# Weight staging reworked: raw weights loaded over the low-part buffers, high parts staged through PSUM, first-tile gathers and fills rearranged

A Trainium2 kernel in raw Bass, reviewed for correctness before it was run.

## The reference

~~~python
import numpy as np
import jax
import jax.numpy as jnp
def _softmax(x, axis=-1):
    return jax.nn.softmax(x, axis=axis)
def _gelu(x):
    return jax.nn.gelu(x, approximate=True)
def _silu(x):
    return jax.nn.silu(x)
def _sigmoid(x):
    return jax.nn.sigmoid(x)
def _layernorm(x, axis=-1, eps=1e-05):
    m = jnp.mean(x, axis=axis, keepdims=True)
    v = jnp.var(x, axis=axis, keepdims=True)
    return (x - m) / jnp.sqrt(v + eps)
def _scatter_add(tgt, idx, src, axis=0):
    return tgt.at[idx].add(src)
def _segment_sum(src, seg, n):
    return jax.ops.segment_sum(src, seg, n)
kernel_name = 'mk_rec_standalone_d1_rec_r8_72999e'
def setup_inputs(seed: int=0):
    np.random.seed(seed)
    _w = jnp.asarray
    def _rec_inputs():
        import jax
        import jax.numpy as jnp
        _rk = jax.random.key(seed)
        r_ids = jnp.stack([jax.random.randint(jax.random.fold_in(jax.random.fold_in(_rk, 1), 0), (2048,), 449, 999945, jnp.int32), jax.random.randint(jax.random.fold_in(jax.random.fold_in(_rk, 1), 1), (2048,), 18, 999839, jnp.int32), jax.random.randint(jax.random.fold_in(jax.random.fold_in(_rk, 1), 2), (2048,), 611, 999903, jnp.int32), jax.random.randint(jax.random.fold_in(jax.random.fold_in(_rk, 1), 3), (2048,), 200, 999716, jnp.int32), jax.random.randint(jax.random.fold_in(jax.random.fold_in(_rk, 1), 4), (2048,), 1, 999701, jnp.int32), jax.random.randint(jax.random.fold_in(jax.random.fold_in(_rk, 1), 5), (2048,), 64, 999919, jnp.int32), jax.random.randint(jax.random.fold_in(jax.random.fold_in(_rk, 1), 6), (2048,), 28, 999409, jnp.int32), jax.random.randint(jax.random.fold_in(jax.random.fold_in(_rk, 1), 7), (2048,), 49, 999881, jnp.int32), jax.random.randint(jax.random.fold_in(jax.random.fold_in(_rk, 1), 8), (2048,), 81, 999921, jnp.int32), jax.random.randint(jax.random.fold_in(jax.random.fold_in(_rk, 1), 9), (2048,), 341, 999959, jnp.int32), jax.random.randint(jax.random.fold_in(jax.random.fold_in(_rk, 1), 10), (2048,), 145, 999885, jnp.int32), jax.random.randint(jax.random.fold_in(jax.random.fold_in(_rk, 1), 11), (2048,), 1564, 999830, jnp.int32), jax.random.randint(jax.random.fold_in(jax.random.fold_in(_rk, 1), 12), (2048,), 427, 999549, jnp.int32), jax.random.randint(jax.random.fold_in(jax.random.fold_in(_rk, 1), 13), (2048,), 331, 999050, jnp.int32), jax.random.randint(jax.random.fold_in(jax.random.fold_in(_rk, 1), 14), (2048,), 3, 999906, jnp.int32), jax.random.randint(jax.random.fold_in(jax.random.fold_in(_rk, 1), 15), (2048,), 62, 999689, jnp.int32), jax.random.randint(jax.random.fold_in(jax.random.fold_in(_rk, 1), 16), (2048,), 30, 999653, jnp.int32), jax.random.randint(jax.random.fold_in(jax.random.fold_in(_rk, 1), 17), (2048,), 574, 999883, jnp.int32), jax.random.randint(jax.random.fold_in(jax.random.fold_in(_rk, 1), 18), (2048,), 275, 999449, jnp.int32), jax.random.randint(jax.random.fold_in(jax.random.fold_in(_rk, 1), 19), (2048,), 6, 999437, jnp.int32), jax.random.randint(jax.random.fold_in(jax.random.fold_in(_rk, 1), 20), (2048,), 171, 999767, jnp.int32), jax.random.randint(jax.random.fold_in(jax.random.fold_in(_rk, 1), 21), (2048,), 782, 999991, jnp.int32), jax.random.randint(jax.random.fold_in(jax.random.fold_in(_rk, 1), 22), (2048,), 11, 999726, jnp.int32), jax.random.randint(jax.random.fold_in(jax.random.fold_in(_rk, 1), 23), (2048,), 276, 999500, jnp.int32), jax.random.randint(jax.random.fold_in(jax.random.fold_in(_rk, 1), 24), (2048,), 29, 999909, jnp.int32), jax.random.randint(jax.random.fold_in(jax.random.fold_in(_rk, 1), 25), (2048,), 42, 124982, jnp.int32)], axis=1)
        return r_ids
    r_ids = _rec_inputs()
    def _L0_rec_setup():
        import jax, jax.numpy as jnp
        import numpy as np
        B, F, E, H = (512, 26, 64, 125000)
        D = F * E
        key = jax.random.key(seed)
        ks = jax.random.split(key, 12)
        s = 0.02
        return {'ids': jax.random.randint(ks[0], (B, F), 0, H), 'emb': jax.random.normal(ks[1], (H, E), jnp.float32) * s, 'cross_w': jax.random.normal(ks[2], (3, D), jnp.float32) * s, 'cross_b': jnp.zeros((3, D), jnp.float32), 'w1': jax.random.normal(ks[3], (D, 1024), jnp.float32) * s, 'b1': jnp.zeros((1024,), jnp.float32), 'w2': jax.random.normal(ks[4], (1024, 512), jnp.float32) * s, 'b2': jnp.zeros((512,), jnp.float32), 'w3': jax.random.normal(ks[5], (512, 256), jnp.float32) * s, 'b3': jnp.zeros((256,), jnp.float32), 'out_w': jax.random.normal(ks[6], (D + 256, 1), jnp.float32) * s, 'out_b': jnp.zeros((), jnp.float32)}
    _L0_rec_all = _L0_rec_setup()
    _L0_rec_in = {k: v for k, v in _L0_rec_all.items() if k in ('emb', 'cross_w', 'cross_b', 'w1', 'b1', 'w2', 'b2', 'w3', 'b3', 'out_w', 'out_b')}
    del _L0_rec_all
    return {'r_ids': r_ids, 'L0_rec_emb': _L0_rec_in['emb'], 'L0_rec_cross_w': _L0_rec_in['cross_w'], 'L0_rec_cross_b': _L0_rec_in['cross_b'], 'L0_rec_w1': _L0_rec_in['w1'], 'L0_rec_b1': _L0_rec_in['b1'], 'L0_rec_w2': _L0_rec_in['w2'], 'L0_rec_b2': _L0_rec_in['b2'], 'L0_rec_w3': _L0_rec_in['w3'], 'L0_rec_b3': _L0_rec_in['b3'], 'L0_rec_out_w': _L0_rec_in['out_w'], 'L0_rec_out_b': _L0_rec_in['out_b']}
def reference(r_ids, L0_rec_emb, L0_rec_cross_w, L0_rec_cross_b, L0_rec_w1, L0_rec_b1, L0_rec_w2, L0_rec_b2, L0_rec_w3, L0_rec_b3, L0_rec_out_w, L0_rec_out_b):
    import jax
    import jax.numpy as jnp
    def _L0_rec_ref(ids, emb, cross_w, cross_b, w1, b1, w2, b2, w3, b3, out_w, out_b):
        import jax, jax.numpy as jnp
        import numpy as np
        B, F, E, H = (512, 26, 64, 125000)
        D = F * E
        x0 = emb[ids].reshape(ids.shape[0], -1)
        x = x0
        for i in range(cross_w.shape[0]):
            s = x @ cross_w[i]
            x = x0 * s[:, None] + cross_b[i] + x
        h = jax.nn.relu(x0 @ w1 + b1)
        h = jax.nn.relu(h @ w2 + b2)
        h = jax.nn.relu(h @ w3 + b3)
        logit = jnp.concatenate([x, h], axis=1) @ out_w + out_b
        return jax.nn.sigmoid(logit)
    y = _L0_rec_ref(r_ids, L0_rec_emb, L0_rec_cross_w, L0_rec_cross_b, L0_rec_w1, L0_rec_b1, L0_rec_w2, L0_rec_b2, L0_rec_w3, L0_rec_b3, L0_rec_out_w, L0_rec_out_b)
    return y
_drawn_inputs = setup_inputs
def setup_inputs(seed=0):
    import zlib
    import numpy as np
    out = dict(_drawn_inputs(seed))
    spreads = {'L0_rec_cross_b': (0.0, 0.8),
     'L0_rec_b1': (0.0, 0.8),
     'L0_rec_b2': (0.0, 0.8),
     'L0_rec_b3': (0.0, 0.494)}
    factors = {'L0_rec_emb': 8.0,
     'L0_rec_cross_w': 8.0,
     'L0_rec_w1': 8.0,
     'L0_rec_w2': 8.0,
     'L0_rec_w3': 8.0}
    for name, (base, spread) in spreads.items():
        noise = np.random.default_rng([zlib.crc32(name.encode()), seed]).standard_normal(out[name].shape)
        drawn = base * np.exp(spread * noise) if base else spread * noise
        out[name] = jnp.asarray(drawn.astype(out[name].dtype))
    for name, factor in factors.items():
        out[name] = (out[name] * factor).astype(out[name].dtype)
    return out
~~~

## The kernel before

This version passed the check below.

~~~python
import concourse.bass as bass
from concourse import mybir
from contextlib import ExitStack
def dcn_ranker_kernel(nc, r_ids, emb, cross_w, cross_b, w1, b1, w2, b2, w3, b3, out_w, out_b, out):
    F32 = mybir.dt.float32
    F32R = mybir.dt.float32r
    I32 = mybir.dt.int32
    ALU = mybir.AluOpType
    ACT = mybir.ActivationFunctionType
    P = 128
    B, F = r_ids.shape
    H, E = emb.shape
    D = F * E
    N1, N2, N3 = w1.shape[1], w2.shape[1], w3.shape[1]
    CROSS = cross_w.shape[0]
    TILES = B // P
    K1, K2, K3 = D // P, N1 // P, N2 // P
    VECS = CROSS + 1
    W1C = N1 + VECS
    FPK = P // E
    SIZES = [4, 4, 3, 2]
    NG = len(SIZES)
    GROUPS = [list(range(sum(SIZES[:g]), sum(SIZES[:g + 1]))) for g in range(NG)]
    assert sum(SIZES) == K1
    LAST_SIZES = [4, 4, 2, 1, 1, 1]
    LAST_GROUPS = [list(range(sum(LAST_SIZES[:g]), sum(LAST_SIZES[:g + 1]))) for g in range(len(LAST_SIZES))]
    assert sum(LAST_SIZES) == K1
    def groups(t):
        return LAST_GROUPS if t == TILES - 1 else GROUPS
    FIRST = GROUPS[0][-1] * FPK + FPK
    FINAL = LAST_GROUPS[3][0] * FPK
    assert FIRST % 8 == 0
    def checked(t, f):
        if t == 0 and f < FIRST:
            return False
        return f % 8 == 1 or t == TILES - 1 and f >= FINAL
    def fields(ks):
        return range(ks[0] * FPK, (ks[-1] + 1) * FPK)
    cut = -(-W1C // 3)
    cut += cut % 2
    PIECES = [(0, cut), (cut, W1C - (W1C - cut) // 2), (W1C - (W1C - cut) // 2, W1C)]
    assert all((b - a) % 2 == 0 and 256 <= b - a <= 512 for a, b in PIECES)
    HB = N1 // P // 2
    assert N1 % P == 0 and N2 == 4 * P and N3 <= 512 and NG % 2 == 0 and HB * P <= 512
    STAGE = N1
    W2K, W3K = STAGE // N2, STAGE // N3
    LOADS = [("w1", k, 1) for k in range(K1)]
    LOADS += [("w2", k, W2K) for k in range(0, K2, W2K)]
    LOADS += [("w3", k, W3K) for k in range(0, K3, W3K)]
    SLOTS = 4
    W2_SPLIT = K1 + K2 // W2K
    FREED = [8, 9]
    SLOT = [n % SLOTS if n <= FREED[1] else 2 + n % 2 for n in range(len(LOADS))]
    BEFORE = [max((m for m in range(n) if SLOT[m] == SLOT[n]), default=None) for n in range(len(LOADS))]
    USE = [sum(SLOT[m] == SLOT[n] for m in range(n + 1)) for n in range(len(LOADS))]
    SPLITS = [range(0, 6), range(6, 10), range(10, 13), range(13, len(LOADS))]
    assert GROUPS[1][-1] * P + P == STAGE and FREED == [max(n for n in range(len(LOADS)) if SLOT[n] == i) for i in range(2)]
    assert all(GROUPS[g][-1] < SPLITS[g].stop for g in range(NG))
    ctx = ExitStack()
    with ctx:
        def sb(name, shape, dt=F32):
            return ctx.enter_context(nc.sbuf_tensor(name, shape, dt))
        def pb(name):
            return ctx.enter_context(nc.psum_tensor(name, [P, 512], F32))
        def sem(name):
            return ctx.enter_context(nc.semaphore(name))
        w1_hi, w1_lo = sb("w1_hi", [P, K1, W1C], F32R), sb("w1_lo", [P, K1, W1C], F32R)
        w2_hi, w2_lo = sb("w2_hi", [P, K2, N2], F32R), sb("w2_lo", [P, K2, N2], F32R)
        w3_hi, w3_lo = sb("w3_hi", [P, K3, N3], F32R), sb("w3_lo", [P, K3, N3], F32R)
        stage = sb("stage", [P, SLOTS, STAGE])
        h1, h2, h3 = stage[:, 2, :], stage[:, 3, 0:N2], stage[:, 3, N2:N2 + N3]
        b1_rows, b2_rows, b3_rows = sb("b1_rows", [P, N1]), sb("b2_rows", [P, N2]), sb("b3_rows", [P, N3])
        out_w_rows = sb("out_w_rows", [P, N3])
        out_b_rows = sb("out_b_rows", [P, 1])
        x_raw = sb("x_raw", [P, D])
        assert 2 * STAGE >= D
        x_buf = [x_raw[:, :], stage[:, 0:2, :].rearrange("p s c -> p (s c)")]
        xT_hi, xT_lo = sb("xT_hi", [P, K1, P], F32R), sb("xT_lo", [P, K1, P], F32R)
        h1T_hi, h1T_lo = sb("h1T_hi", [P, K2, P], F32R), sb("h1T_lo", [P, K2, P], F32R)
        h2T_hi, h2T_lo = sb("h2T_hi", [P, K3, P], F32R), sb("h2T_lo", [P, K3, P], F32R)
        end_row = sb("end_row", [P, E])
        ids = sb("ids", [P, TILES * F], I32)
        idx = sb("idx", [P, TILES * F], I32)
        assert 2 * TILES * F <= N1
        clamped, wrap = b1_rows[:, 0:TILES * F], b1_rows[:, TILES * F:2 * TILES * F]
        VR = (2 * CROSS + 1) * K1
        vec_rows = sb("vec_rows", [VR, P])
        vec_cols = sb("vec_cols", [P, VR])
        identity = sb("identity", [P, P])
        ones = sb("ones", [P, P])
        bias_sums = sb("bias_sums", [P, CROSS, K1])
        products = sb("products", [P, K1])
        sums, partials = sb("sums", [P, CROSS]), sb("partials", [P, CROSS])
        consts = sb("consts", [P, CROSS])
        dots = sb("dots", [P, TILES, VECS])
        h3_dots = sb("h3_dots", [P, TILES])
        scale = sb("scale", [P, TILES])
        term = sb("term", [P, TILES])
        logits = sb("logits", [P, TILES])
        result = sb("result", [P, TILES])
        table = sb("table", [P, 1])
        l1_bank = [pb(f"l1_bank{i}") for i in range(3)]
        l2_bank = pb("l2_bank")
        x_bank = [pb(f"x_bank{i}") for i in range(2)]
        h_bank = [pb(f"h_bank{i}") for i in range(2)]
        l3_bank = h_bank[1]
        H1_LAST = [h_bank[0], x_bank[0], h_bank[1], x_bank[1]]
        QB = K2 // len(H1_LAST)
        NH = N2 // 2
        L2_LAST, H2_LAST = [l2_bank, l1_bank[0]], [h_bank[0], x_bank[0]]
        ids_loaded = sem("ids_loaded")
        end_row_loaded = sem("end_row_loaded")
        buf_filled = [sem(f"buf_filled{b}") for b in range(2)]
        vecs_loaded = sem("vecs_loaded")
        rows_loaded = sem("rows_loaded")
        stage_loaded = [sem(f"stage_loaded{i}") for i in range(SLOTS)]
        hi_split = sem("hi_split")
        weights_split = sem("weights_split")
        identity_set = sem("identity_set")
        ones_set = sem("ones_set")
        vecs_transposed = sem("vecs_transposed")
        vec_cols_ready = sem("vec_cols_ready")
        cross_hi_ready = sem("cross_hi_ready")
        cross_ready = sem("cross_ready")
        partials_ready = sem("partials_ready")
        consts_summed = sem("consts_summed")
        consts_ready = sem("consts_ready")
        gathered = [[sem(f"gathered{b}_{g}") for g in range(NG)] for b in range(2)]
        gathered_last = [sem(f"gathered_last{g}") for g in range(len(LAST_GROUPS))]
        idx_ready = sem("idx_ready")
        x_transposed = sem("x_transposed")
        xT_hi_ready = sem("xT_hi_ready")
        xT_ready = sem("xT_ready")
        l1_done = sem("l1_done")
        h1_ready = sem("h1_ready")
        dots_ready = sem("dots_ready")
        h1_transposed = sem("h1_transposed")
        h1T_hi_ready = sem("h1T_hi_ready")
        h1T_ready = sem("h1T_ready")
        l2_done = sem("l2_done")
        h2_ready = sem("h2_ready")
        h2_transposed = sem("h2_transposed")
        h2T_hi_ready = sem("h2T_hi_ready")
        h2T_ready = sem("h2T_ready")
        l3_done = sem("l3_done")
        h3_ready = sem("h3_ready")
        h3_read = sem("h3_read")
        chained = sem("chained")
        logits_ready = sem("logits_ready")
        result_ready = sem("result_ready")
        stored = sem("stored")
        block = ctx.enter_context(nc.Block())
        @block.sync
        def _(sync):
            sync.dma_start(ids[:, :], r_ids.rearrange("(p t) f -> p (t f)", p=P)).then_inc(ids_loaded, 16)
            for n, (name, k, m) in enumerate(LOADS):
                if BEFORE[n] is not None:
                    sync.wait_ge(weights_split, BEFORE[n] + 1)
                src = {"w1": w1, "w2": w2, "w3": w3}[name][k * P:(k + m) * P, :]
                dst = stage[:, SLOT[n], :]
                if m > 1:
                    src = src.rearrange("(m p) c -> p m c", m=m)
                    dst = dst.rearrange("p (m c) -> p m c", m=m)
                sync.dma_start(dst, src).then_inc(stage_loaded[SLOT[n]], 16)
                if n == K1 - 1:
                    sync.wait_ge(idx_ready, 2)
                    for rows, vec in ((b1_rows, b1), (b2_rows, b2), (b3_rows, b3), (out_w_rows, out_w[D:D + N3, 0]), (out_b_rows, out_b)):
                        sync.dma_start(rows[:, :], vec.rearrange("(o n) -> o n", o=1).broadcast_to([P, rows.shape[1]])).then_inc(rows_loaded, 16)
            sync.wait_ge(result_ready, 1)
            sync.dma_start(out[:, 0].rearrange("(p t) -> p t", p=P), result[:, :]).then_inc(stored, 16)
            sync.wait_ge(stored, 16)
        @block.gpsimd
        def _(pool):
            pool.memset(identity[:, :], 0.0).then_inc(identity_set, 1)
            pool.wait_ge(identity_set, 1)
            pool.affine_select(out=identity[:, :], in_=identity[:, :], compare_op=ALU.not_equal, fill=1.0,
                               base=0, pattern=[[-1, P]], channel_multiplier=1).then_inc(identity_set, 1)
            pool.memset(ones[:, :], 1.0).then_inc(ones_set, 1)
            last_id = pool.to_reg(H - 1)
            for t in range(TILES):
                for g, ks in enumerate(groups(t)):
                    if t == 0:
                        pool.wait_ge(idx_ready, 1 if g == 0 else 2)
                    if t > 0 or g > 0:
                        pool.wait_ge(buf_filled[t % 2], NG * (t // 2) + g + t % 2)
                    landed = gathered_last[g] if t == TILES - 1 else gathered[t % 2][g]
                    for f in fields(ks):
                        dst = x_buf[t % 2][:, f * E:(f + 1) * E]
                        rows = bass.IndirectOffsetOnAxis(ap=idx[:, t * F + f:t * F + f + 1], axis=0)
                        if checked(t, f):
                            pool.indirect_dma_start(out=dst, out_offset=None, in_=emb, in_offset=rows,
                                                    bounds_check=last_id, oob_is_err=False).then_inc(landed, 16)
                        else:
                            pool.indirect_dma_start(out=dst, out_offset=None, in_=emb, in_offset=rows).then_inc(landed, 16)
        @block.scalar
        def _(act):
            act.dma_start(vec_rows[0:CROSS * K1, :], cross_w.rearrange("v (k p) -> (v k) p", p=P)).then_inc(vecs_loaded, 16)
            act.dma_start(vec_rows[CROSS * K1:VECS * K1, :],
                          out_w[0:D, 0].rearrange("(k p) -> k p", p=P)).then_inc(vecs_loaded, 16)
            act.dma_start(vec_rows[VECS * K1:VR, :], cross_b.rearrange("v (k p) -> (v k) p", p=P)).then_inc(vecs_loaded, 16)
            act.dma_start(end_row[:, :], emb[H - 1:H, :].broadcast_to([P, E])).then_inc(end_row_loaded, 16)
            act.wait_ge(ones_set, 1)
            act.activation(table[:, :], ones[:, 0:1], ACT.Sigmoid)
            def split_hi(n):
                name, k, m = LOADS[n]
                act.wait_ge(stage_loaded[SLOT[n]], 16 * USE[n])
                dst = {"w1": w1_hi, "w2": w2_hi, "w3": w3_hi}[name][:, k:k + m, 0:STAGE // m]
                src = stage[:, SLOT[n], :].rearrange("p (m c) -> p m c", m=m)
                act.activation(dst, src, ACT.Copy).then_inc(hi_split, 1)
            def fill(t, g):
                fs = [f for f in fields(groups(t)[g]) if checked(t, f)]
                step = fs[1] - fs[0] if len(fs) > 1 else 1
                assert fs == list(range(fs[0], fs[-1] + 1, step))
                act.activation(x_buf[t % 2][:, 0:D].rearrange("p (f e) -> p f e", e=E)[:, fs[0]:fs[-1] + 1:step, :],
                               end_row[:, :].rearrange("p (o e) -> p o e", o=1).broadcast_to([P, len(fs), E]),
                               ACT.Copy).then_inc(buf_filled[t % 2], 1)
            def x_hi(t, g):
                act.wait_ge(x_transposed, NG * t + g + 1)
                ks = groups(t)[g]
                act.activation(xT_hi[:, ks[0]:ks[-1] + 1, :].rearrange("p k b -> p (k b)"),
                               x_bank[g % 2][:, 0:len(ks) * P], ACT.Copy).then_inc(xT_hi_ready, 1)
                if t + 2 < TILES:
                    for i, later in enumerate(groups(t + 2)):
                        if (ks[0] if g else 0) <= later[-1] <= ks[-1]:
                            fill(t + 2, i)
            def h1_hi(t):
                for half in range(2):
                    act.wait_ge(h1_transposed, 2 * t + half + 1)
                    act.activation(h1T_hi[:, half * HB:(half + 1) * HB, :].rearrange("p k b -> p (k b)"),
                                   h_bank[half][:, 0:HB * P], ACT.Relu).then_inc(h1T_hi_ready, 1)
            def h2_hi(t):
                act.wait_ge(h2_transposed, t + 1)
                act.activation(h2T_hi[:, :, :].rearrange("p k b -> p (k b)"), h_bank[0][:, 0:K3 * P],
                               ACT.Relu).then_inc(h2T_hi_ready, 1)
            def h2_hi_last(t):
                for half, bank in enumerate(H2_LAST):
                    act.wait_ge(h2_transposed, t + half + 1)
                    act.activation(h2T_hi[:, half * K3 // 2:(half + 1) * K3 // 2, :].rearrange("p k b -> p (k b)"),
                                   bank[:, 0:NH], ACT.Relu).then_inc(h2T_hi_ready, 1)
            def h1_hi_last(t):
                for q, bank in enumerate(H1_LAST):
                    act.wait_ge(h1_transposed, 2 * t + q + 1)
                    act.activation(h1T_hi[:, q * QB:(q + 1) * QB, :].rearrange("p k b -> p (k b)"),
                                   bank[:, 0:QB * P], ACT.Relu).then_inc(h1T_hi_ready, 1)
            def first_step():
                for g in range(NG):
                    for n in SPLITS[g]:
                        split_hi(n)
                        if n == FREED[0] + 2:
                            act.wait_ge(weights_split, FREED[0] + 1)
                            fill(1, 0)
                            fill(1, 1)
                        if n == FREED[1] + 2:
                            act.wait_ge(weights_split, FREED[1] + 1)
                            fill(1, 2)
                            fill(1, 3)
                    x_hi(0, g)
                h1_hi(0)
            def step(t):
                x_hi(t, 0)
                h2_hi(t - 1)
                x_hi(t, 1)
                x_hi(t, 2)
                x_hi(t, 3)
                h1_hi(t)
            def last_step(t):
                x_hi(t, 0)
                h2_hi(t - 1)
                x_hi(t, 1)
                for g in range(2, len(LAST_GROUPS)):
                    x_hi(t, g)
                h1_hi_last(t)
                h2_hi_last(t)
            act.wait_ge(end_row_loaded, 16)
            for g in range(1, NG):
                fill(0, g)
            act.wait_ge(vecs_transposed, 1)
            act.activation(vec_cols[:, :], h_bank[0][:, 0:VR], ACT.Copy).then_inc(vec_cols_ready, 1)
            act.wait_ge(vec_cols_ready, 1)
            act.activation(w1_hi[:, :, N1:W1C], vec_cols[:, 0:VECS * K1].rearrange("p (v k) -> p k v", v=VECS),
                           ACT.Copy).then_inc(cross_hi_ready, 1)
            first_step()
            for t in range(1, TILES - 1):
                step(t)
            last_step(TILES - 1)
            act.wait_ge(logits_ready, 1)
            act.activation(result[:, :], logits[:, :], ACT.Sigmoid).then_inc(result_ready, 1)
        @block.vector
        def _(dve):
            links = [0]
            def link(instruction):
                links[0] += 1
                instruction.then_inc(chained, 1)
                dve.wait_ge(chained, links[0])
            def split_lo(n):
                name, k, m = LOADS[n]
                dve.wait_ge(hi_split, n + 1)
                hi, lo = {"w1": (w1_hi, w1_lo), "w2": (w2_hi, w2_lo), "w3": (w3_hi, w3_lo)}[name]
                src = stage[:, SLOT[n], :].rearrange("p (m c) -> p m c", m=m)
                dve.tensor_tensor(lo[:, k:k + m, 0:STAGE // m], src, hi[:, k:k + m, 0:STAGE // m].bitcast(F32),
                                  ALU.subtract).then_inc(weights_split, 1)
            def x_lo(t, g):
                dve.wait_ge(xT_hi_ready, NG * t + g + 1)
                ks = groups(t)[g]
                dve.tensor_tensor(xT_lo[:, ks[0]:ks[-1] + 1, :].rearrange("p k b -> p (k b)"), x_bank[g % 2][:, 0:len(ks) * P],
                                  xT_hi[:, ks[0]:ks[-1] + 1, :].rearrange("p k b -> p (k b)").bitcast(F32),
                                  ALU.subtract).then_inc(xT_ready, 1)
            def relu_lo(bank, cols, hi, lo, done):
                dve.scalar_tensor_tensor(out=lo, in0=bank[:, 0:cols], scalar=0.0, in1=hi.bitcast(F32),
                                         op0=ALU.max, op1=ALU.subtract).then_inc(done, 1)
            def l1_out(t):
                for i, ((a, b), bank) in enumerate(zip(PIECES, l1_bank)):
                    e = min(b, N1)
                    dve.wait_ge(l1_done, len(PIECES) * t + i + 1)
                    dve.tensor_tensor(h1[:, a:e], bank[:, 0:e - a], b1_rows[:, a:e], ALU.add).then_inc(h1_ready, 1)
            def dots_out(t):
                a = PIECES[-1][0]
                dve.tensor_copy(dots[:, t, :],
                                l1_bank[-1][:, N1 - a:W1C - a]).then_inc(dots_ready, 1)
            def l2_out(t):
                dve.wait_ge(l2_done, t + 1)
                dve.tensor_tensor(h2[:, :], l2_bank[:, 0:N2], b2_rows[:, :], ALU.add).then_inc(h2_ready, 1)
            def l2_out_last(t):
                for half, bank in enumerate(L2_LAST):
                    dve.wait_ge(l2_done, t + half + 1)
                    part = slice(half * NH, (half + 1) * NH)
                    dve.tensor_tensor(h2[:, part], bank[:, 0:NH], b2_rows[:, part], ALU.add).then_inc(h2_ready, 1)
            def h2_lo_last(t):
                for half, bank in enumerate(H2_LAST):
                    dve.wait_ge(h2T_hi_ready, t + half + 1)
                    part = slice(half * K3 // 2, (half + 1) * K3 // 2)
                    relu_lo(bank, NH, h2T_hi[:, part, :].rearrange("p k b -> p (k b)"),
                            h2T_lo[:, part, :].rearrange("p k b -> p (k b)"), h2T_ready)
            def l3_out(t):
                dve.wait_ge(l3_done, t + 1)
                dve.tensor_tensor(h3[:, :], l3_bank[:, 0:N3], b3_rows[:, :], ALU.add).then_inc(h3_ready, 1)
                dve.wait_ge(h3_ready, t + 1)
                dve.scalar_tensor_tensor(out=h3[:, :], in0=h3[:, :], scalar=0.0, in1=out_w_rows[:, :], op0=ALU.max,
                                         op1=ALU.mult, accum_out=h3_dots[:, t:t + 1]).then_inc(h3_read, 1)
            def h1_lo(t):
                for half in range(2):
                    dve.wait_ge(h1T_hi_ready, 2 * t + half + 1)
                    part = slice(half * HB, (half + 1) * HB)
                    relu_lo(h_bank[half], HB * P, h1T_hi[:, part, :].rearrange("p k b -> p (k b)"),
                            h1T_lo[:, part, :].rearrange("p k b -> p (k b)"), h1T_ready)
            def h1_lo_last(t):
                for q, bank in enumerate(H1_LAST):
                    dve.wait_ge(h1T_hi_ready, 2 * t + q + 1)
                    part = slice(q * QB, (q + 1) * QB)
                    relu_lo(bank, QB * P, h1T_hi[:, part, :].rearrange("p k b -> p (k b)"),
                            h1T_lo[:, part, :].rearrange("p k b -> p (k b)"), h1T_ready)
            def h2_lo(t):
                dve.wait_ge(h2T_hi_ready, t + 1)
                relu_lo(h_bank[0], K3 * P, h2T_hi[:, :, :].rearrange("p k b -> p (k b)"),
                        h2T_lo[:, :, :].rearrange("p k b -> p (k b)"), h2T_ready)
            def cross_consts():
                b = vec_cols[:, VECS * K1:VR].rearrange("p (v k) -> p v k", v=CROSS)
                link(dve.tensor_copy(bias_sums[:, 0, :], b[:, 0, :]))
                for i in range(1, CROSS):
                    link(dve.tensor_tensor(bias_sums[:, i, :], bias_sums[:, i - 1, :], b[:, i, :], ALU.add))
                for i in range(CROSS):
                    link(dve.tensor_tensor_reduce(out=products[:, :], in0=bias_sums[:, i, :],
                                                  in1=vec_cols[:, (i + 1) * K1:(i + 2) * K1], scale=1.0, scalar=0.0,
                                                  op0=ALU.mult, op1=ALU.add, accum_out=sums[:, i:i + 1]))
                dve.tensor_copy(partials[:, :], sums[:, :]).then_inc(partials_ready, 1)
            def cross_logits():
                dve.wait_ge(consts_ready, 1)
                dve.wait_ge(dots_ready, TILES)
                link(dve.tensor_scalar(scale[:, :], dots[:, :, 0], 1.0, None, ALU.add))
                for i in range(1, CROSS):
                    link(dve.tensor_tensor(term[:, :], scale[:, :], dots[:, :, i], ALU.mult))
                    link(dve.scalar_tensor_tensor(out=scale[:, :], in0=term[:, :], scalar=consts[:, i - 1:i],
                                                  in1=scale[:, :], op0=ALU.add, op1=ALU.add))
                link(dve.tensor_tensor(scale[:, :], scale[:, :], dots[:, :, CROSS], ALU.mult))
                link(dve.tensor_scalar(term[:, :], scale[:, :], consts[:, CROSS - 1:CROSS], out_b_rows[:, 0:1], ALU.add, ALU.add))
            def first_step():
                for g in range(NG):
                    for n in SPLITS[g]:
                        split_lo(n)
                    if g == 0:
                        cross_consts()
                    x_lo(0, g)
                dve.wait_ge(consts_summed, 1)
                dve.tensor_copy(consts[:, :], h_bank[1][:, 0:CROSS]).then_inc(consts_ready, 1)
                dve.wait_ge(rows_loaded, 5 * 16)
                dve.wait_ge(weights_split, len(LOADS))
                l1_out(0)
                dots_out(0)
                h1_lo(0)
            def begin(t):
                x_lo(t, 0)
                l2_out(t - 1)
                h2_lo(t - 1)
                l3_out(t - 1)
                x_lo(t, 1)
                x_lo(t, 2)
            def step(t):
                begin(t)
                x_lo(t, 3)
                l1_out(t)
                dots_out(t)
                h1_lo(t)
            def last_step(t):
                begin(t)
                for g in range(3, len(LAST_GROUPS)):
                    x_lo(t, g)
                l1_out(t)
                h1_lo_last(t)
                dots_out(t)
                cross_logits()
                l2_out_last(t)
                h2_lo_last(t)
                l3_out(t)
            def to_indices(a, b):
                c, w = clamped[:, a:b], wrap[:, a:b]
                link(dve.tensor_scalar(c, ids[:, a:b], float(-H), float(H - 1), ALU.max, ALU.min))
                if b > FIRST:
                    last = (TILES - 1) * F + FINAL - a
                    every, given = (x.rearrange("p (t f) -> p t f", f=F)[:, :, 1::8] for x in (clamped, ids[:, :]))
                    link(dve.tensor_scalar(every, given, float(-H), float(H), ALU.max, ALU.min))
                    link(dve.tensor_scalar(c[:, last:], ids[:, a + last:b], float(-H), float(H), ALU.max, ALU.min))
                link(dve.tensor_scalar(w, c, 0.0, float(H), ALU.is_lt, ALU.mult))
                link(dve.tensor_tensor(idx[:, a:b], c, w, ALU.add))
                dve.sem_inc(idx_ready, 1)
            dve.wait_ge(ids_loaded, 16)
            to_indices(0, FIRST)
            to_indices(FIRST, TILES * F)
            dve.wait_ge(cross_hi_ready, 1)
            dve.tensor_tensor(w1_lo[:, :, N1:W1C], vec_cols[:, 0:VECS * K1].rearrange("p (v k) -> p k v", v=VECS),
                              w1_hi[:, :, N1:W1C].bitcast(F32), ALU.subtract).then_inc(cross_ready, 1)
            first_step()
            for t in range(1, TILES - 1):
                step(t)
            last_step(TILES - 1)
            dve.wait_ge(h3_read, TILES)
            dve.tensor_tensor(logits[:, :], term[:, :], h3_dots[:, :], ALU.add).then_inc(logits_ready, 1)
        @block.tensor
        def _(pe):
            def three_passes(bank_of, hi, lo, w_hi, w_lo, k, last_k):
                for n, (x, w) in enumerate(((hi, w_hi), (hi, w_lo), (lo, w_hi))):
                    for bank, a, b in bank_of:
                        done = pe.matmul(bank[:, 0:b - a], x[:, k, :], w[:, k, a:b],
                                         start=(k == 0 and n == 0), stop=(k == last_k and n == 2))
                return done
            def transpose_x(t, g):
                if NG * t + g >= 2:
                    pe.wait_ge(xT_ready, NG * t + g - 1)
                ks = groups(t)[g]
                if t == TILES - 1:
                    pe.wait_ge(gathered_last[g], 16 * len(ks) * FPK)
                else:
                    pe.wait_ge(gathered[t % 2][g], 16 * len(ks) * FPK * (t // 2 + 1))
                for i, k in enumerate(ks):
                    done = pe.transpose(x_bank[g % 2][:, i * P:(i + 1) * P], x_buf[t % 2][:, k * P:(k + 1) * P], identity[:, :])
                done.then_inc(x_transposed, 1)
            def l1(t, g, part=slice(None), first=False):
                ks = groups(t)[g][part]
                if ks[0] == 0 and t > 0:
                    pe.wait_ge(dots_ready, t)
                pe.wait_ge(xT_ready, NG * t + g + 1)
                for k in ks:
                    if first:
                        pe.wait_ge(weights_split, k + 1)
                    if k < K1 - 1:
                        three_passes([(l1_bank[i], a, b) for i, (a, b) in enumerate(PIECES)],
                                     xT_hi, xT_lo, w1_hi, w1_lo, k, K1 - 1)
                    else:
                        for i, (a, b) in enumerate(PIECES):
                            three_passes([(l1_bank[i], a, b)], xT_hi, xT_lo, w1_hi, w1_lo, k, K1 - 1).then_inc(l1_done, 1)
            def h1_chunks(t, bank, ks):
                for i, k in enumerate(ks):
                    piece = next(n for n, (a, b) in enumerate(PIECES) if (k + 1) * P <= b)
                    pe.wait_ge(h1_ready, len(PIECES) * t + piece + 1)
                    done = pe.transpose(bank[:, i * P:(i + 1) * P], h1[:, k * P:(k + 1) * P], identity[:, :])
                done.then_inc(h1_transposed, 1)
            def transpose_h1(t):
                for half in range(2):
                    if half == 1 and t > 0:
                        pe.wait_ge(h3_ready, t)
                    h1_chunks(t, h_bank[half], range(half * HB, (half + 1) * HB))
            def transpose_h1_last(t):
                pe.wait_ge(h3_ready, t)
                for q, bank in enumerate(H1_LAST):
                    h1_chunks(t, bank, range(q * QB, (q + 1) * QB))
            def l2(t, ks):
                pe.wait_ge(h1T_ready, 2 * t + 1 + ks[-1] // HB)
                for k in ks:
                    done = three_passes([(l2_bank, 0, N2)], h1T_hi, h1T_lo, w2_hi, w2_lo, k, K2 - 1)
                if ks[-1] == K2 - 1:
                    done.then_inc(l2_done, 1)
            def l2_last(t):
                for q in range(len(H1_LAST)):
                    pe.wait_ge(h1T_ready, 2 * t + 1 + q)
                    ks = range(q * QB, (q + 1) * QB)
                    order = [(k, half) for k in ks for half in range(2)] if ks[-1] < K2 - 1 else \
                        [(k, half) for half in range(2) for k in ks]
                    for k, half in order:
                        for n, (x, w) in enumerate(((h1T_hi, w2_hi), (h1T_hi, w2_lo), (h1T_lo, w2_hi))):
                            done = pe.matmul(L2_LAST[half][:, 0:NH], x[:, k, :], w[:, k, half * NH:(half + 1) * NH],
                                             start=(k == 0 and n == 0), stop=(k == K2 - 1 and n == 2))
                        if k == K2 - 1:
                            done.then_inc(l2_done, 1)
            def transpose_h2(t):
                pe.wait_ge(h2_ready, t + 1)
                for i in range(K3):
                    done = pe.transpose(h_bank[0][:, i * P:(i + 1) * P], h2[:, i * P:(i + 1) * P], identity[:, :])
                done.then_inc(h2_transposed, 1)
            def transpose_h2_last(t):
                for half, bank in enumerate(H2_LAST):
                    pe.wait_ge(h2_ready, t + half + 1)
                    for i in range(K3 // 2):
                        k = half * K3 // 2 + i
                        done = pe.transpose(bank[:, i * P:(i + 1) * P], h2[:, k * P:(k + 1) * P], identity[:, :])
                    done.then_inc(h2_transposed, 1)
            def l3(t, halves=1):
                for half in range(halves):
                    pe.wait_ge(h2T_ready, t + half + 1)
                    for k in range(half * K3 // halves, (half + 1) * K3 // halves):
                        done = three_passes([(l3_bank, 0, N3)], h2T_hi, h2T_lo, w3_hi, w3_lo, k, K3 - 1)
                done.then_inc(l3_done, 1)
            BODY, LAST = slice(0, -1), slice(-1, None)
            def first_step():
                transpose_x(0, 0)
                for g in range(NG):
                    l1(0, g, BODY, first=True)
                    if g < NG - 1:
                        transpose_x(0, g + 1)
                    l1(0, g, LAST, first=True)
                pe.wait_ge(ones_set, 1)
                pe.wait_ge(partials_ready, 1)
                pe.matmul(h_bank[1][:, 0:CROSS], ones[:, :], partials[:, :], start=True, stop=True).then_inc(consts_summed, 1)
                pe.wait_ge(consts_ready, 1)
                transpose_h1(0)
                pe.wait_ge(weights_split, W2_SPLIT)
                l2(0, range(0, HB))
            def begin(t):
                transpose_x(t, 0)
                l2(t - 1, range(HB, K2))
                l1(t, 0, slice(0, 1))
                transpose_h2(t - 1)
                l1(t, 0, slice(1, -1))
                l3(t - 1)
                transpose_x(t, 1)
                l1(t, 0, LAST)
                l1(t, 1, BODY)
                transpose_x(t, 2)
                l1(t, 1, LAST)
            def step(t):
                begin(t)
                l1(t, 2, BODY)
                transpose_x(t, 3)
                l1(t, 2, LAST)
                l1(t, 3)
                transpose_h1(t)
                l2(t, range(0, HB))
            def last_step(t):
                begin(t)
                for g in range(3, len(LAST_GROUPS)):
                    transpose_x(t, g)
                    l1(t, g - 1)
                l1(t, len(LAST_GROUPS) - 1)
                transpose_h1_last(t)
                l2_last(t)
                transpose_h2_last(t)
                l3(t, halves=2)
            pe.wait_ge(identity_set, 2)
            pe.wait_ge(vecs_loaded, 3 * 16)
            pe.transpose(h_bank[0][:, 0:VR], vec_rows[:, :], identity[0:VR, 0:VR]).then_inc(vecs_transposed, 1)
            pe.wait_ge(cross_ready, 1)
            first_step()
            for t in range(1, TILES - 1):
                step(t)
            last_step(TILES - 1)
_INS = ["r_ids", "L0_rec_emb", "L0_rec_cross_w", "L0_rec_cross_b", "L0_rec_w1", "L0_rec_b1", "L0_rec_w2", "L0_rec_b2",
        "L0_rec_w3", "L0_rec_b3", "L0_rec_out_w", "L0_rec_out_b"]
def kernel(**inputs):
    import numpy as _np
    import concourse.bacc as _bacc
    from concourse import mybir as _mybir
    from concourse.bass_utils import run_bass_kernel_spmd as _run
    nc = _bacc.Bacc("TRN2", target_bir_lowering=False, num_devices=1)
    arrays, args = {}, []
    for name in _INS:
        a = _np.ascontiguousarray(inputs[name])
        if a.ndim == 0:
            a = a.reshape(1)
        arrays[f"in_{name}"] = a
        args.append(nc.dram_tensor(f"in_{name}", a.shape, _mybir.dt.from_np(a.dtype), kind="ExternalInput").ap())
    rows = inputs["r_ids"].shape[0]
    args.append(nc.dram_tensor("out_0", (rows, 1), _mybir.dt.float32, kind="ExternalOutput").ap())
    dcn_ranker_kernel(nc, *args)
    r = _run(nc, [arrays], core_ids=[0])
    return r.results[0]["out_0"]
~~~

## The change

The four-slot staging ring is removed. Each weight block is loaded straight into the bytes that will later hold its low part, so no weight DMA has to wait for a staging slot. ScalarE rounds a block to its high part and copies that to idle PSUM banks in halves; VectorE subtracts the PSUM copy from the raw block in place. The last three loads are split after the first tile's layer 1. Both x buffers become plain tensors, and the first tile's fields from `FIRST` on use bounds-checked gathers over a prefilled end row.

~~~diff
--- before.py
+++ after.py
@@ -30,10 +30,10 @@
     FIRST = GROUPS[0][-1] * FPK + FPK
     FINAL = LAST_GROUPS[3][0] * FPK
     assert FIRST % 8 == 0
     def checked(t, f):
-        if t == 0 and f < FIRST:
-            return False
+        if t == 0:
+            return f >= FIRST
         return f % 8 == 1 or t == TILES - 1 and f >= FINAL
     def fields(ks):
         return range(ks[0] * FPK, (ks[-1] + 1) * FPK)
     cut = -(-W1C // 3)
@@ -41,21 +41,15 @@
     PIECES = [(0, cut), (cut, W1C - (W1C - cut) // 2), (W1C - (W1C - cut) // 2, W1C)]
     assert all((b - a) % 2 == 0 and 256 <= b - a <= 512 for a, b in PIECES)
     HB = N1 // P // 2
     assert N1 % P == 0 and N2 == 4 * P and N3 <= 512 and NG % 2 == 0 and HB * P <= 512
-    STAGE = N1
-    W2K, W3K = STAGE // N2, STAGE // N3
+    WIDTH = N1
+    W2K, W3K = WIDTH // N2, WIDTH // N3
     LOADS = [("w1", k, 1) for k in range(K1)]
     LOADS += [("w2", k, W2K) for k in range(0, K2, W2K)]
     LOADS += [("w3", k, W3K) for k in range(0, K3, W3K)]
-    SLOTS = 4
-    W2_SPLIT = K1 + K2 // W2K
-    FREED = [8, 9]
-    SLOT = [n % SLOTS if n <= FREED[1] else 2 + n % 2 for n in range(len(LOADS))]
-    BEFORE = [max((m for m in range(n) if SLOT[m] == SLOT[n]), default=None) for n in range(len(LOADS))]
-    USE = [sum(SLOT[m] == SLOT[n] for m in range(n + 1)) for n in range(len(LOADS))]
-    SPLITS = [range(0, 6), range(6, 10), range(10, 13), range(13, len(LOADS))]
-    assert GROUPS[1][-1] * P + P == STAGE and FREED == [max(n for n in range(len(LOADS)) if SLOT[n] == i) for i in range(2)]
+    SPLITS = [range(0, 6), range(6, 10), range(10, 13), range(13, 15)]
+    LATE = range(15, len(LOADS))
     assert all(GROUPS[g][-1] < SPLITS[g].stop for g in range(NG))
     ctx = ExitStack()
     with ctx:
         def sb(name, shape, dt=F32):
@@ -63,19 +57,18 @@
         def pb(name):
             return ctx.enter_context(nc.psum_tensor(name, [P, 512], F32))
         def sem(name):
             return ctx.enter_context(nc.semaphore(name))
-        w1_hi, w1_lo = sb("w1_hi", [P, K1, W1C], F32R), sb("w1_lo", [P, K1, W1C], F32R)
-        w2_hi, w2_lo = sb("w2_hi", [P, K2, N2], F32R), sb("w2_lo", [P, K2, N2], F32R)
-        w3_hi, w3_lo = sb("w3_hi", [P, K3, N3], F32R), sb("w3_lo", [P, K3, N3], F32R)
-        stage = sb("stage", [P, SLOTS, STAGE])
-        h1, h2, h3 = stage[:, 2, :], stage[:, 3, 0:N2], stage[:, 3, N2:N2 + N3]
+        with nc.sbuf_tensor("w1_raw", [P, K1, W1C], F32) as w1_raw, nc.sbuf_tensor("w2_raw", [P, K2, N2], F32) as w2_raw, \
+                nc.sbuf_tensor("w3_raw", [P, K3, N3], F32) as w3_raw:
+            pass
+        w1_lo, w2_lo, w3_lo = sb("w1_lo", [P, K1, W1C], F32R), sb("w2_lo", [P, K2, N2], F32R), sb("w3_lo", [P, K3, N3], F32R)
+        w1_hi, w2_hi, w3_hi = sb("w1_hi", [P, K1, W1C], F32R), sb("w2_hi", [P, K2, N2], F32R), sb("w3_hi", [P, K3, N3], F32R)
+        h1, h2, h3 = sb("h1", [P, N1]), sb("h2", [P, N2]), sb("h3", [P, N3])
         b1_rows, b2_rows, b3_rows = sb("b1_rows", [P, N1]), sb("b2_rows", [P, N2]), sb("b3_rows", [P, N3])
         out_w_rows = sb("out_w_rows", [P, N3])
         out_b_rows = sb("out_b_rows", [P, 1])
-        x_raw = sb("x_raw", [P, D])
-        assert 2 * STAGE >= D
-        x_buf = [x_raw[:, :], stage[:, 0:2, :].rearrange("p s c -> p (s c)")]
+        x_buf = [sb(f"x_raw{b}", [P, D]) for b in range(2)]
         xT_hi, xT_lo = sb("xT_hi", [P, K1, P], F32R), sb("xT_lo", [P, K1, P], F32R)
         h1T_hi, h1T_lo = sb("h1T_hi", [P, K2, P], F32R), sb("h1T_lo", [P, K2, P], F32R)
         h2T_hi, h2T_lo = sb("h2T_hi", [P, K3, P], F32R), sb("h2T_lo", [P, K3, P], F32R)
         end_row = sb("end_row", [P, E])
@@ -107,14 +100,28 @@
         H1_LAST = [h_bank[0], x_bank[0], h_bank[1], x_bank[1]]
         QB = K2 // len(H1_LAST)
         NH = N2 // 2
         L2_LAST, H2_LAST = [l2_bank, l1_bank[0]], [h_bank[0], x_bank[0]]
+        HI_BANK = [l2_bank, h_bank[1], h_bank[0]]
+        HALF = WIDTH // 2
+        def parts(n):
+            name, k, m = LOADS[n]
+            of = {"w1": (w1_raw, w1_hi, w1_lo), "w2": (w2_raw, w2_hi, w2_lo), "w3": (w3_raw, w3_hi, w3_lo)}[name]
+            return [w[:, k:k + m, 0:WIDTH // m] for w in of]
+        def half_of(part, i):
+            m = part.shape[1]
+            return part[:, :, i * HALF:(i + 1) * HALF] if m == 1 else part[:, i * m // 2:(i + 1) * m // 2, :]
+        def like(bank, part):
+            return bank[:, 0:HALF].rearrange("p (m c) -> p m c", m=part.shape[1])
+        def splits_done(n):
+            return 2 * min(n + 1, LATE[0]) + max(0, n + 1 - LATE[0])
         ids_loaded = sem("ids_loaded")
         end_row_loaded = sem("end_row_loaded")
         buf_filled = [sem(f"buf_filled{b}") for b in range(2)]
         vecs_loaded = sem("vecs_loaded")
         rows_loaded = sem("rows_loaded")
-        stage_loaded = [sem(f"stage_loaded{i}") for i in range(SLOTS)]
+        weights_loaded = [sem(f"weights_loaded{n}") for n in range(len(LOADS))]
+        hi_staged = sem("hi_staged")
         hi_split = sem("hi_split")
         weights_split = sem("weights_split")
         identity_set = sem("identity_set")
         ones_set = sem("ones_set")
@@ -153,16 +160,10 @@
         @block.sync
         def _(sync):
             sync.dma_start(ids[:, :], r_ids.rearrange("(p t) f -> p (t f)", p=P)).then_inc(ids_loaded, 16)
             for n, (name, k, m) in enumerate(LOADS):
-                if BEFORE[n] is not None:
-                    sync.wait_ge(weights_split, BEFORE[n] + 1)
-                src = {"w1": w1, "w2": w2, "w3": w3}[name][k * P:(k + m) * P, :]
-                dst = stage[:, SLOT[n], :]
-                if m > 1:
-                    src = src.rearrange("(m p) c -> p m c", m=m)
-                    dst = dst.rearrange("p (m c) -> p m c", m=m)
-                sync.dma_start(dst, src).then_inc(stage_loaded[SLOT[n]], 16)
+                src = {"w1": w1, "w2": w2, "w3": w3}[name][k * P:(k + m) * P, :].rearrange("(m p) c -> p m c", m=m)
+                sync.dma_start(parts(n)[0], src).then_inc(weights_loaded[n], 16)
                 if n == K1 - 1:
                     sync.wait_ge(idx_ready, 2)
                     for rows, vec in ((b1_rows, b1), (b2_rows, b2), (b3_rows, b3), (out_w_rows, out_w[D:D + N3, 0]), (out_b_rows, out_b)):
                         sync.dma_start(rows[:, :], vec.rearrange("(o n) -> o n", o=1).broadcast_to([P, rows.shape[1]])).then_inc(rows_loaded, 16)
@@ -201,18 +202,25 @@
             act.dma_start(end_row[:, :], emb[H - 1:H, :].broadcast_to([P, E])).then_inc(end_row_loaded, 16)
             act.wait_ge(ones_set, 1)
             act.activation(table[:, :], ones[:, 0:1], ACT.Sigmoid)
             def split_hi(n):
-                name, k, m = LOADS[n]
-                act.wait_ge(stage_loaded[SLOT[n]], 16 * USE[n])
-                dst = {"w1": w1_hi, "w2": w2_hi, "w3": w3_hi}[name][:, k:k + m, 0:STAGE // m]
-                src = stage[:, SLOT[n], :].rearrange("p (m c) -> p m c", m=m)
-                act.activation(dst, src, ACT.Copy).then_inc(hi_split, 1)
+                raw, hi, _ = parts(n)
+                act.wait_ge(weights_loaded[n], 16)
+                act.activation(hi, raw, ACT.Copy).then_inc(hi_split, 1)
+                if n in LATE:
+                    return
+                act.wait_ge(hi_split, n + 1)
+                for i in range(2):
+                    place = 2 * n + i
+                    if place >= len(HI_BANK):
+                        act.wait_ge(weights_split, place - len(HI_BANK) + 1)
+                    half = half_of(hi, i)
+                    act.activation(like(HI_BANK[place % len(HI_BANK)], half), half.bitcast(F32), ACT.Copy).then_inc(hi_staged, 1)
             def fill(t, g):
                 fs = [f for f in fields(groups(t)[g]) if checked(t, f)]
                 step = fs[1] - fs[0] if len(fs) > 1 else 1
                 assert fs == list(range(fs[0], fs[-1] + 1, step))
-                act.activation(x_buf[t % 2][:, 0:D].rearrange("p (f e) -> p f e", e=E)[:, fs[0]:fs[-1] + 1:step, :],
+                act.activation(x_buf[t % 2][:, :].rearrange("p (f e) -> p f e", e=E)[:, fs[0]:fs[-1] + 1:step, :],
                                end_row[:, :].rearrange("p (o e) -> p o e", o=1).broadcast_to([P, len(fs), E]),
                                ACT.Copy).then_inc(buf_filled[t % 2], 1)
             def x_hi(t, g):
                 act.wait_ge(x_transposed, NG * t + g + 1)
@@ -245,18 +253,16 @@
             def first_step():
                 for g in range(NG):
                     for n in SPLITS[g]:
                         split_hi(n)
-                        if n == FREED[0] + 2:
-                            act.wait_ge(weights_split, FREED[0] + 1)
-                            fill(1, 0)
-                            fill(1, 1)
-                        if n == FREED[1] + 2:
-                            act.wait_ge(weights_split, FREED[1] + 1)
-                            fill(1, 2)
-                            fill(1, 3)
+                        if n == 0:
+                            cross_hi()
+                        if n == 1:
+                            fills()
                     x_hi(0, g)
                 h1_hi(0)
+                for n in LATE:
+                    split_hi(n)
             def step(t):
                 x_hi(t, 0)
                 h2_hi(t - 1)
                 x_hi(t, 1)
@@ -270,16 +276,20 @@
                 for g in range(2, len(LAST_GROUPS)):
                     x_hi(t, g)
                 h1_hi_last(t)
                 h2_hi_last(t)
-            act.wait_ge(end_row_loaded, 16)
-            for g in range(1, NG):
-                fill(0, g)
-            act.wait_ge(vecs_transposed, 1)
-            act.activation(vec_cols[:, :], h_bank[0][:, 0:VR], ACT.Copy).then_inc(vec_cols_ready, 1)
-            act.wait_ge(vec_cols_ready, 1)
-            act.activation(w1_hi[:, :, N1:W1C], vec_cols[:, 0:VECS * K1].rearrange("p (v k) -> p k v", v=VECS),
-                           ACT.Copy).then_inc(cross_hi_ready, 1)
+            def cross_hi():
+                act.wait_ge(vecs_transposed, 1)
+                act.activation(vec_cols[:, :], h_bank[0][:, 0:VR], ACT.Copy).then_inc(vec_cols_ready, 1)
+                act.wait_ge(vec_cols_ready, 1)
+                act.activation(w1_hi[:, :, N1:W1C], vec_cols[:, 0:VECS * K1].rearrange("p (v k) -> p k v", v=VECS),
+                               ACT.Copy).then_inc(cross_hi_ready, 1)
+            def fills():
+                act.wait_ge(end_row_loaded, 16)
+                for t in range(2):
+                    for g in range(NG):
+                        if t > 0 or g > 0:
+                            fill(t, g)
             first_step()
             for t in range(1, TILES - 1):
                 step(t)
             last_step(TILES - 1)
@@ -292,14 +302,19 @@
                 links[0] += 1
                 instruction.then_inc(chained, 1)
                 dve.wait_ge(chained, links[0])
             def split_lo(n):
-                name, k, m = LOADS[n]
-                dve.wait_ge(hi_split, n + 1)
-                hi, lo = {"w1": (w1_hi, w1_lo), "w2": (w2_hi, w2_lo), "w3": (w3_hi, w3_lo)}[name]
-                src = stage[:, SLOT[n], :].rearrange("p (m c) -> p m c", m=m)
-                dve.tensor_tensor(lo[:, k:k + m, 0:STAGE // m], src, hi[:, k:k + m, 0:STAGE // m].bitcast(F32),
-                                  ALU.subtract).then_inc(weights_split, 1)
+                raw, hi, lo = parts(n)
+                if n in LATE:
+                    dve.wait_ge(hi_split, n + 1)
+                    dve.tensor_tensor(lo, raw, hi.bitcast(F32), ALU.subtract).then_inc(weights_split, 1)
+                    return
+                for i in range(2):
+                    place = 2 * n + i
+                    dve.wait_ge(hi_staged, place + 1)
+                    half = half_of(raw, i)
+                    dve.tensor_tensor(half_of(lo, i), half, like(HI_BANK[place % len(HI_BANK)], half),
+                                      ALU.subtract).then_inc(weights_split, 1)
             def x_lo(t, g):
                 dve.wait_ge(xT_hi_ready, NG * t + g + 1)
                 ks = groups(t)[g]
                 dve.tensor_tensor(xT_lo[:, ks[0]:ks[-1] + 1, :].rearrange("p k b -> p (k b)"), x_bank[g % 2][:, 0:len(ks) * P],
@@ -382,12 +397,13 @@
                     x_lo(0, g)
                 dve.wait_ge(consts_summed, 1)
                 dve.tensor_copy(consts[:, :], h_bank[1][:, 0:CROSS]).then_inc(consts_ready, 1)
                 dve.wait_ge(rows_loaded, 5 * 16)
-                dve.wait_ge(weights_split, len(LOADS))
                 l1_out(0)
                 dots_out(0)
                 h1_lo(0)
+                for n in LATE:
+                    split_lo(n)
             def begin(t):
                 x_lo(t, 0)
                 l2_out(t - 1)
                 h2_lo(t - 1)
@@ -415,8 +431,9 @@
                 c, w = clamped[:, a:b], wrap[:, a:b]
                 link(dve.tensor_scalar(c, ids[:, a:b], float(-H), float(H - 1), ALU.max, ALU.min))
                 if b > FIRST:
                     last = (TILES - 1) * F + FINAL - a
+                    link(dve.tensor_scalar(c[:, 0:F - a], ids[:, a:F], float(-H), float(H), ALU.max, ALU.min))
                     every, given = (x.rearrange("p (t f) -> p t f", f=F)[:, :, 1::8] for x in (clamped, ids[:, :]))
                     link(dve.tensor_scalar(every, given, float(-H), float(H), ALU.max, ALU.min))
                     link(dve.tensor_scalar(c[:, last:], ids[:, a + last:b], float(-H), float(H), ALU.max, ALU.min))
                 link(dve.tensor_scalar(w, c, 0.0, float(H), ALU.is_lt, ALU.mult))
@@ -459,9 +476,10 @@
                     pe.wait_ge(dots_ready, t)
                 pe.wait_ge(xT_ready, NG * t + g + 1)
                 for k in ks:
                     if first:
-                        pe.wait_ge(weights_split, k + 1)
+                        pe.wait_ge(weights_split, splits_done(k))
+                        pe.wait_ge(hi_split, k + 1)
                     if k < K1 - 1:
                         three_passes([(l1_bank[i], a, b) for i, (a, b) in enumerate(PIECES)],
                                      xT_hi, xT_lo, w1_hi, w1_lo, k, K1 - 1)
                     else:
@@ -483,8 +501,12 @@
                 for q, bank in enumerate(H1_LAST):
                     h1_chunks(t, bank, range(q * QB, (q + 1) * QB))
             def l2(t, ks):
                 pe.wait_ge(h1T_ready, 2 * t + 1 + ks[-1] // HB)
+                if t == 0:
+                    last = LOADS.index(("w2", ks[-1] // W2K * W2K, W2K))
+                    pe.wait_ge(weights_split, splits_done(last))
+                    pe.wait_ge(hi_split, last + 1)
                 for k in ks:
                     done = three_passes([(l2_bank, 0, N2)], h1T_hi, h1T_lo, w2_hi, w2_lo, k, K2 - 1)
                 if ks[-1] == K2 - 1:
                     done.then_inc(l2_done, 1)
@@ -512,8 +534,11 @@
                         k = half * K3 // 2 + i
                         done = pe.transpose(bank[:, i * P:(i + 1) * P], h2[:, k * P:(k + 1) * P], identity[:, :])
                     done.then_inc(h2_transposed, 1)
             def l3(t, halves=1):
+                if t == 0:
+                    pe.wait_ge(weights_split, splits_done(len(LOADS) - 1))
+                    pe.wait_ge(hi_split, len(LOADS))
                 for half in range(halves):
                     pe.wait_ge(h2T_ready, t + half + 1)
                     for k in range(half * K3 // halves, (half + 1) * K3 // halves):
                         done = three_passes([(l3_bank, 0, N3)], h2T_hi, h2T_lo, w3_hi, w3_lo, k, K3 - 1)
@@ -527,12 +552,12 @@
                         transpose_x(0, g + 1)
                     l1(0, g, LAST, first=True)
                 pe.wait_ge(ones_set, 1)
                 pe.wait_ge(partials_ready, 1)
+                pe.wait_ge(weights_split, splits_done(LATE[0] - 1))
                 pe.matmul(h_bank[1][:, 0:CROSS], ones[:, :], partials[:, :], start=True, stop=True).then_inc(consts_summed, 1)
                 pe.wait_ge(consts_ready, 1)
                 transpose_h1(0)
-                pe.wait_ge(weights_split, W2_SPLIT)
                 l2(0, range(0, HB))
             def begin(t):
                 transpose_x(t, 0)
                 l2(t - 1, range(HB, K2))
~~~

## The check

The check is the build for the chip, then a run in the instruction-level simulator with its race detector on. The run must end, and the outputs must be finite and agree with the reference within bounds. The ways it can end:

A. it passes
B. a data race: two accesses to the same memory (SBUF, PSUM or DRAM) that nothing orders, a PSUM bank conflict among them
C. a semaphore race: a wait that different increments can meet, or an increment or clear that is not ordered with a wait and can change what the wait sees
D. deadlock or hang: instructions wait on each other for ever, whether the build finds the cycle, the simulator stops, or the run times out
E. NaN or inf turns up in an output or on the way
F. wrong values: finite, but they differ from the reference by more than the check allows
G. a read of memory that was never written or still holds another tile's data, or an access out of bounds
H. the build refuses the kernel: no space, an operand or instruction that the hardware rules do not allow, or a check of the builder such as low-precision accumulation
I. the chip stops the program with an error

## The review, before the run

**Aliasing of raw and lo.** `w1_raw`, `w2_raw` and `w3_raw` are allocated and released, then `w1_lo, w2_lo, w3_lo` are allocated next with the same sizes in the same order (53456, 16384 and 4096 bytes). A stack allocator gives identical addresses. The raw handles are used after release, which is the least familiar construct here. The lo tensors that PE reads are written only by VectorE with F32R output.

Space: the staging ring gave back 16384 bytes, while `h1`/`h2`/`h3` (7168) and the second x buffer (6656) take 13824. The total is about 208,600 bytes, under about 212,800 and below the passing version.

**In-place subtract.** The chain for load n is as follows:
- The DMA completes on its own `weights_loaded[n]`, and ScalarE waits for 16.
- ScalarE reads raw, writes hi and increments `hi_split`.
- `act.wait_ge(hi_split, n + 1)` precedes the two staging copies, so the same-engine read of hi is ordered.
- VectorE waits `hi_staged >= place + 1` before it overwrites raw. The DMA write and ScalarE's read are therefore both finished.
- Late loads wait `hi_split >= n + 1` directly, which covers the same hazards.

The cross columns 1024..1027 of `w1_lo` are disjoint from the DMA's columns 0..1023. The old code already had the same neighbouring-column pattern in `w1_hi`, unordered between ScalarE and VectorE.

**PSUM staging banks.** Place p uses `HI_BANK[p % 3]`, one full bank of 512 fp32.
- From p = 3, ScalarE waits `weights_split >= p - 2`, so VectorE has finished reading place p - 3.
- `h_bank[0]` first serves the vector transpose. `cross_hi()` runs after load 0 (places 0 and 1: `l2_bank`, `h_bank[1]`) and before load 1 (place 2: `h_bank[0]`). `vec_cols_ready` shows that ScalarE's read has completed.
- PE next touches these banks at the consts matmul, after `splits_done(14)` = 30, which is all thirty halves. `transpose_h1(0)` and `l2(0)` come later on PE.
- `x_bank` and `l1_bank` are not used for staging.

**Counts.** There are 18 loads: 13 w1, 4 w2 and 1 w3. Loads 0..14 give two `weights_split` increments each and loads 15..17 give one, for a total of 33.
- Layer 1 waits 2(k+1).
- `l2(0, 0..3)` finds load 14 and waits 30.
- `l2(0, 4..7)` finds load 16 and waits 32.
- `l3(0)` waits 33.

The matching `hi_split` waits are 15, 17 and 18. Only VectorE increments `weights_split`, and only ScalarE increments `hi_split` and `hi_staged`.

**Deadlock.** VectorE waits `cross_hi_ready` before `split_lo(0)`. ScalarE reaches `cross_hi` without needing VectorE, since places 0 and 1 have no wait. Place 3 waits for one split, which VectorE can now do. At group boundaries ScalarE needs only splits that VectorE performs before its `x_lo`; for example, place 26 needs 24, and those lie within loads 0..11. Late splits follow `h1_hi(0)` and `h1_lo(0)`, which need no late weights. PE transposes x(1,0) before waiting for 32.

**Gathers and fills.** `buf_filled[0]` gets 3 from tile 0, so tile 2's waits 4..7 still fit. `buf_filled[1]` gets 4, matching waits 1..4. Every checked field is filled before its gather. The added `tensor_scalar` on columns 8..25 clamps to H, so oversized ids skip and keep the end row. Fields 0..7 were already indexed with H-1. Each step is linked.

**Shapes.** `half_of` and `like` both give [128, 1, 512] for w1 (m=1) and for early w2 (m=2); w3 is late and never staged. The VectorE subtract takes one PSUM input, within the limit on the Trainium skill's PSUM page. No reference to the deleted staging names remains.

**Numerics.** hi is copied in fp32, so lo = raw - hi is unchanged.

**Least trust.** The released raw allocations deserve it: a builder might object, or place lo elsewhere. A separate placement would still compute correctly unless raw then overlapped something live.

Chances: A 0.85, B 0.03, C 0.01, D 0.02, E 0.01, F 0.02, G 0.02, H 0.03, I 0.01.

Forecast: A

## The result

The version passed the check. It also gave the right result on a Trainium2 chip.

## An earlier try

An earlier version of this change failed with a data race:

~~~text
PsumBankConflict: PSUM bank conflict (core 0): Activation WRITE(h_bank0) and the earlier PE WRITE(h_bank0) both use PSUM bank 6, partitions 0-31, and nothing orders them: the earlier instruction is PE instruction #1 and engine Activation is only synchronized with PE instructions through #0. Two engines may not access one 2048-byte PSUM bank within the same 32-partition quadrant at the same time, reads included and whether or not their bytes overlap (here partitions 0-127 on PE and 0-127 on Activation): the bank is one single-ported RAM per partition and the hardware does not arbitrate. On trn2 the NEFF runs to completion and NRT reports TRAINIUM_NC_ERROR_TYPE_PSUM_COLLISION (NRT_EXEC_COMPLETED_WITH_ERR, code 1004), a colliding read can return corrupted data and a colliding Activation or DVE write is mostly dropped; measured for every pairing of a PE write, an Activation read or write and a DVE read or write in one block, clean across quadrants and across banks. Order the two with a semaphore wait, or put them on different banks. (neuron-cc's scheduler fences such pairs, in a pass concourse does not run; Tile serializes the accesses to each PSUM bank.)
[cut]
~~~

From that version to this one:

~~~diff
--- before.py
+++ after.py
@@ -254,8 +254,9 @@
                 for g in range(NG):
                     for n in SPLITS[g]:
                         split_hi(n)
+                        if n == 0:
+                            cross_hi()
                         if n == 1:
-                            cross_hi()
                             fills()
                     x_hi(0, g)
                 h1_hi(0)
~~~

## Why

**The bank that the earlier try got wrong.** PE writes `h_bank[0]` first, in `pe.transpose(h_bank[0][:, 0:VR], ...)`. ScalarE reads it in `cross_hi()`. ScalarE then reuses it as `HI_BANK[2]`, the staging bank of place 2, which is the first half of load 1.

Place 2 is below `len(HI_BANK)`, so the `weights_split` wait in `split_hi` does not apply to it. The order must come from `act.wait_ge(vecs_transposed, 1)` inside `cross_hi()`. This version calls `cross_hi()` after load 0, whose places 0 and 1 use `l2_bank` and `h_bank[1]`. The transpose is therefore complete before place 2, and `act.wait_ge(vec_cols_ready, 1)` completes ScalarE's own read.

The earlier try called `cross_hi()` after load 1. The tool reported an Activation write to `h_bank0` against an earlier PE write, with nothing ordering them. The diff between the versions only moves that call, so the move decides the point.

Read from the code, the earlier order also held a cycle, which the error shown does not mention. On ScalarE, place 3 in `split_hi(1)` waits for `weights_split >= 1`, and `cross_hi()` stands after it. On VectorE, `dve.wait_ge(cross_hi_ready, 1)` stands before `split_lo(0)`, which makes the first `weights_split` increment. Each would wait for the other. The new position removes that as well.

**Reuse of the three banks.** From place 3 on, place p waits for `place - len(HI_BANK) + 1` halves, so half p - 3 is finished before its bank is overwritten. VectorE reads place p only after `dve.wait_ge(hi_staged, place + 1)`. A ScalarE wait one lower would leave its write unordered with VectorE's read of the same bank (not run).

**Handing the banks to PE.** Before the consts matmul, PE waits for `splits_done(LATE[0] - 1)`, which is 30: all thirty halves. PE has also already waited for `xT_ready` of 4, which VectorE raises after `split_lo(14)`. Whether that alone would satisfy the detector is not settled.

**Raw and low parts in the same bytes.** For loads 0 to 14 ScalarE finishes hi before it stages it, and VectorE subtracts only after staging; for the late loads VectorE waits for `hi_split` instead. The DMA and ScalarE's read of raw therefore precede the overwrite. The lo tensors are allocated first after the release, in the order of the raw ones. The pass shows that the build accepts the released handles. No addresses are printed, so exact coincidence is inferred.

Allocating the three hi tensors first would, on the same inference, put raw under hi. On a chip ScalarE would then round in place and the subtraction would give zero, losing the low part (not run).

**Late loads.** Loads 15 to 17 give one increment each and come after `h1_lo(0)`, so `h1T_ready` does not cover them. `l2(0, ...)` over chunks 4 to 7 waits for 32 and `l3(0)` for 33. A threshold of 17, the value of the removed `W2_SPLIT`, would be met long before loads 15 and 16 are split. PE could then read `w2_lo` while VectorE writes it (not run).

**Gathers and fills.** With 2048 rows there are 16 tiles. Buffer 0 gets 3 + 7·4 = 31 fills, and tile 14 waits for 28 to 31. Buffer 1 gets 7·4 + 6 = 34, and tile 15 waits for 29 to 34. Fields 0 to 7 of tile 0 keep indices clamped to H - 1, because the second `to_indices` call writes `idx` from `FIRST` on. The fields clamped to H are filled first. Leaving out a fill while keeping its `buf_filled` increment would expose bytes that a skipped row never wrote (not run).

## On a chip

The version gave the right result on a Trainium2 chip, so for this program the question was answered by a run. In general a simulator pass does not show how closely two engines come to the same bank in real time: the Trainium skill's PSUM page says the hardware neither arbitrates nor stalls there, and that reads near the edge of an overlap can be wrong even with no error raised. One right chip run does not prove the ordering; that rests on the waits in the code.

## The review in hindsight

The forecast was right. The deciding step was "`cross_hi()` runs after load 0 (places 0 and 1: `l2_bank`, `h_bank[1]`) and before load 1 (place 2: `h_bank[0]`)". That is exactly the order in which the earlier try differed, and the review tied it to the bank each place uses instead of trusting the helper's position.

The deadlock paragraph closed the second danger of the same placement, with "ScalarE reaches `cross_hi` without needing VectorE, since places 0 and 1 have no wait". It did not say that one load later would break both the bank order and the progress.

Its choice of least trusted place, the released raw allocations, was a fair doubt about the builder. The earlier try shows that the more fragile spot was the position of `cross_hi()`.

## What to carry to other kernels

When idle PSUM banks are lent to a new staging scheme, list every earlier and later user of each bank. Check the first round separately, because a ring's reuse wait usually does not cover its first slots. A call moved by one loop trip can lose the only semaphore wait between two engines on a bank, so trace which wait precedes the first write. When a work item is cut in halves, recount every threshold on its semaphore, including those of consumers that run much later.
